# A change to a kernel

A Trainium2 kernel in raw Bass. Each change is traced through the code before it is run; then its result is given, and at the end why.

## The inputs

From the reference program:

~~~python
kernel_name = 'mk_decoder_preln_d1_seqx_r8_ec7f9f'
~~~

The reference program's inputs, by name, type and shape:

~~~text
x: float32 [32, 64, 256]
ctx_1024: float32 [32, 64, 128]
L0_attn_wq: float32 [256, 256]
L0_attn_wk: float32 [256, 256]
L0_attn_wv: float32 [256, 256]
L0_attn_wo: float32 [256, 256]
L0_attn_gq: float32 [256]
L0_attn_gk: float32 [256]
L0_attn_gv: float32 [256]
L0_attn_go: float32 [256]
L0_xattn_Wq: float32 [256, 2048]
L0_xattn_Wk: float32 [128, 2048]
L0_xattn_Wv: float32 [128, 2048]
L0_xattn_Wo: float32 [2048, 256]
L0_xattn_gq: float32 [128]
L0_xattn_gk: float32 [128]
L0_ffn_router_w: float32 [8, 256]
L0_ffn_gate_w: float32 [8, 688, 256]
L0_ffn_up_w: float32 [8, 688, 256]
L0_ffn_down_w: float32 [8, 256, 688]
~~~

## The kernel

This version passes the check below. Parts that the changes do not touch are left out, as marked.

~~~python
import concourse.bass as bass
from concourse import mybir
from contextlib import ExitStack
import math
F32 = mybir.dt.float32
F16 = mybir.dt.float16
BF16 = mybir.dt.bfloat16
I32 = mybir.dt.int32
U32 = mybir.dt.uint32
U16 = mybir.dt.uint16
ALU = mybir.AluOpType
ACT = mybir.ActivationFunctionType
AX = mybir.AxisListType
B, S, C = 32, 64, 256
P = 128
NT = B * S // P
NCH = C // P
H1, D1 = 16, 16
# ... lines 19 to 23 left out
IDENT, ONES, BEFORE, CONSTS = 0, 128, 256, 384
# ... lines 25 to 27 left out
        self.engine, self.semaphore, self.count = engine, semaphore, 0
# ... lines 29 to 43 left out
W_UP = 64.0
NE, FF = 8, 688
FT = -(-FF // P)
FL = FF - (FT - 1) * P
GUC, DC = 2 * NCH * FF, FT * C
EC = GUC + DC
# ... lines 50 to 52 left out
NG, GT = 4, 4
# ... lines 54 to 56 left out
VW = D1 + 1
NSPLIT = 10
SPLIT = H2 * D2 // 2
def need(engine, semaphore, count):
    if count > 0:
        engine.wait_ge(semaphore, count)
def attention(nc, sem, dram, x_sb, cst, ao, hT, wq, wk, wvo, cT, ck):
    ctx = ExitStack()
    sb = lambda n, s, d: ctx.enter_context(nc.sbuf_tensor(n, s, d))
    pb = lambda n, s, d: ctx.enter_context(nc.psum_tensor(n, s, d))
    with ctx:
# ... lines 68 to 76 left out
        identh = sb("identh", [P, P], F16)
# ... lines 78 to 90 left out
        kd = sb("kd", [P, P], F32)
        dk = [sb(f"dk{i}", [P, P], F32) for i in range(2)]
        q_f = [sb(f"q_f{i}", [P, NM, P], F32) for i in range(2)]
        k_f = [sb(f"k_f{i}", [P, NM, P], F32) for i in range(2)]
# ... lines 95 to 101 stand in the diff
        junk = sb("junk", [P, C], F32)
        ssq = sb("ssq", [P, NPAIRS, 2], F32)
        ln_o = sb("ln_o", [P, NPAIRS, 2], F32)
        rms_o = sb("rms_o", [P, NPAIRS, 2], F32)
# ... lines 106 to 116 left out
        hp = sb("hp", [P, 2, 2, C], F16)
        wvT_raw = sb("wvT_raw", [P, H2, CC], F32)
        raw = [sb(f"a_raw{i}", [P, SPLIT], F32) for i in range(2)]
        wo2_raw = ao
        ss = pb("bank_s", [P, 2, 512], F32)
        pt, qb, kb, g0, g1, g2 = (pb("bank_" + n, [P, 512], F32) for n in ("pt", "q", "k", "g0", "g1", "g2"))
# ... lines 123 to 128 stand in the diff
        wabs_ready, wsum_ready, w_rounded, w_ready = (sem("a_" + n) for n in ("wabs_ready", "wsum_ready", "w_rounded", "w_ready"))
        u_done, sc_done, yq_done, z_done, kd_done, t_done, zT_done = (sem("a_" + n) for n in ("u_done", "sc_done", "yq_done", "z_done", "kd_done", "t_done", "zT_done"))
        q_done, k_done, v_done, qf_done, kf_done, vb_done = (sem("a_" + n) for n in ("q_done", "k_done", "v_done", "qf_done", "kf_done", "vb_done"))
        rows_done, s_done, mx_done, sub_done, exp_done, p_done, pT_done, o_done, rden_done, ao_done = (
            sem("a_" + n) for n in ("rows_done", "s_done", "mx_done", "sub_done", "exp_done", "p_done", "pT_done", "o_done", "rden_done", "ao_done"))
        ug_done, sq_done, rms_done, so_done, yo_done, zo_done, zt_done, zoT_done, wo_done = (
            sem("a_" + n) for n in ("ug_done", "sq_done", "rms_done", "so_done", "yo_done", "zo_done", "zt_done", "zoT_done", "wo_done"))
        x_done, st_done, rs_done, h_done, hh_done, hl_done, ht_done, hT_done = (
            sem("a_" + n) for n in ("x_done", "st_done", "rs_done", "h_done", "hh_done", "hl_done", "ht_done", "hT_done"))
        high_done, up_done, low_done, vo_done, vo_high, vo_low = (sem("a_" + n) for n in ("high_done", "up_done", "low_done", "vo_done", "vo_high", "vo_low"))
        half = SPLIT
        splits = [(dram["wq2"][k * P:(k + 1) * P, i * half:(i + 1) * half], wq[:, 0, k, i * half:(i + 1) * half], wq[:, 1, k, i * half:(i + 1) * half], W_UP, 1) for k in range(NCH) for i in range(2)]
        splits += [(dram["wk2"][:, i * half:(i + 1) * half], wk[:, 0, i * half:(i + 1) * half], wk[:, 1, i * half:(i + 1) * half], W_UP, 1) for i in range(2)]
        splits += [(dram["ctxT"][:, i * half:(i + 1) * half], cT[:, 2 * i:2 * i + 2, 0], cT[:, 2 * i:2 * i + 2, 1], CTX_UP, 2) for i in range(2)]
        splits += [(dram["ctx"][:, i * half:(i + 1) * half], ck[:, 0, 4 * i:4 * i + 4, :], ck[:, 1, 4 * i:4 * i + 4, :], CTX_UP, 4) for i in range(2)]
        steps = range(-4, NT + 7)
        def tile(i):
            return 0 <= i < NT
        def pair(t, lag):
            j, rest = divmod(t - lag, 2)
            return j if rest == 0 and 0 <= j < NPAIRS else None
# ... lines 150 to 153 left out
        with nc.Block() as block:
            @block.sync
            def _(sp_):
                xv = dram["x"].rearrange("(t a) s c -> (a s) t c", a=2)
                for i in range(4):
# ... lines 159 to 170 stand in the diff
                pool.wait_ge(in_c, 16)
                def key_scale(i):
                    pool.wait_ge(sc_done, 2 * i + 2)
                    need(pool, t_done, i)
                    nc.gpsimd.tensor_scalar(kd[:, :], cst[:, IDENT:IDENT + P], deq[:, i, 1:2], None, ALU.mult).then_inc(kd_done, 1)
                def gained(j):
                    pool.wait_ge(ao_done, 2 * j + 2)
                    need(pool, zo_done, j)
                    nc.gpsimd.tensor_tensor(ug[:, :, :], ao2[j % 2][:, :, :], gains[:, 3, :].unsqueeze(1).to_broadcast([P, 2, C]), ALU.mult).then_inc(ug_done, 1)
                def h_low(j):
# ... lines 181 to 188 stand in the diff
                        gained(pair(t, 2))
                    if pair(t, 7) is not None:
                        h_low(pair(t, 7))
                    if tile(t + 4):
                        key_scale(t + 4)
                    if t % 2 and 0 <= (t + 3) // 2 < NSPLIT:
                        split_low((t + 3) // 2)
            @block.scalar
            def _(act):
# ... lines 198 to 208 left out
                nc.scalar.activation(ln[:, 1, :], rms2[:, :], ACT.Ln, bias=cst[:, CONSTS + 1:CONSTS + 2]).then_inc(norm_ready, 1)
# ... lines 210 to 223 left out
                def turned(i):
                    act.wait_ge(t_done, i + 1)
                    need(act, k_done, i - 1)
                    need(act, v_done, i - 1)
                    nc.scalar.copy(zT[i % 2][:, :, :].rearrange("p j n -> p (j n)"), g0[:, :].bitcast(BF16)[:, 0:QKV * C]).then_inc(zT_done, 1)
                    need(act, kf_done, i - 1)
                    nc.scalar.copy(dk[i % 2][:, :], g0[:, 3 * P:4 * P]).then_inc(zT_done, 1)
                def query(i):
                    act.wait_ge(q_done, i + 1)
                    need(act, s_done, i - 1)
                    nc.scalar.copy(q_f[i % 2][:, :, :].rearrange("p m n -> p (m n)"), qb[:, :]).then_inc(qf_done, 1)
                def value(i):
                    act.wait_ge(v_done, i + 1)
                    need(act, o_done, i - 2)
                    nc.scalar.activation(vb[i % 3][:, :, 0:D1], g2[:, 0:C].rearrange("p (h d) -> p h d", d=D1), ACT.Identity, scale=deq[:, i, 2:3]).then_inc(vb_done, 1)
                def exponent(i):
                    act.wait_ge(sub_done, i + 1)
                    nc.scalar.activation(sp[i % 2][:, :, :], sp[i % 2][:, :, :], ACT.Exp, scale=deq[:, i, 0:1]).then_inc(exp_done, 1)
# ... lines 242 to 248 stand in the diff
                        need(act, sq_done, 2 * j + a)
                        nc.scalar.activation(junk[:, :], ao2[j % 2][:, a, :], ACT.Square, accum_out=ssq[:, j, a:a + 1]).then_inc(sq_done, 1)
                    act.wait_ge(sq_done, 2 * j + 2)
                    links.link(nc.scalar.activation(ln_o[:, j, :], ssq[:, j, :], ACT.Ln, scale=1.0 / C, bias=cst[:, CONSTS + 1:CONSTS + 2]))
# ... lines 253 to 258 left out
                def turned_out(j):
                    act.wait_ge(zt_done, j + 1)
                    need(act, wo_done, j)
                    nc.scalar.copy(zoT[:, :, :, :].rearrange("p a k n -> p (a k n)"), g0[:, :].bitcast(BF16)[:, 0:2 * C]).then_inc(zoT_done, 1)
                def second_norm(j):
                    act.wait_ge(st_done, 2 * j + 2)
                    links.link(nc.scalar.activation(ln_h[:, j, :], mv_o[:, j, :, 1], ACT.Ln, bias=cst[:, CONSTS:CONSTS + 1]))
                    nc.scalar.activation(rstd_h[:, j, :], ln_h[:, j, :], ACT.Exp, scale=-0.5, bias=cst[:, CONSTS + 6:CONSTS + 7]).then_inc(rs_done, 1)
                def h_high(j):
# ... lines 268 to 279 stand in the diff
                for t in steps:
                    if pair(t, 2) is not None:
                        squares(pair(t, 2))
                    if pair(t, 4) is not None:
# ... lines 284 to 289 stand in the diff
                        quantise(t + 4)
                    if tile(t):
                        turned_probs(t, 1)
                    if tile(t + 2):
# ... lines 294 to 300 left out
                    if pair(t, 3) is not None:
                        quantise_out(pair(t, 3))
                    if t % 2 and 0 <= (t + 3) // 2 < NSPLIT:
                        split_high((t + 3) // 2)
                    if pair(t, 6) is not None:
# ... lines 306 to 308 left out
            def _(dve):
# ... lines 310 to 313 left out
                nc.vector.tensor_copy(ident16[:, :], cst[:, IDENT:IDENT + P]).then_inc(id_ready, 1)
                nc.vector.tensor_copy(identh[:, :], cst[:, IDENT:IDENT + P]).then_inc(id_ready, 1)
# ... lines 316 to 363 left out
                def shifted(i):
# ... lines 365 to 369 left out
                    nc.vector.tensor_tensor(sp[i % 2][:, :, :], scores, mx[i % 2][:, :].unsqueeze(2).to_broadcast([P, H1, S]), ALU.subtract).then_inc(sub_done, 1)
                def outputs(i):
                    j = i // 2
                    dve.wait_ge(o_done, i + 1)
# ... lines 374 to 377 left out
                    nc.vector.tensor_tensor(ao2[j % 2][:, i % 2, :].rearrange("p (h d) -> p h d", d=D1), o_heads[:, :, 0:D1],
                                            rden[:, :].unsqueeze(2).to_broadcast([P, H1, D1]), ALU.mult).then_inc(ao_done, 1)
# ... lines 380 to 392 left out
                def residual(j):
                    dve.wait_ge(wo_done, j + 1)
                    dve.wait_ge(so_done, 2 * j + 2)
                    for a in range(2):
                        nc.vector.scalar_tensor_tensor(out=x_sb[:, 2 * j + a, :], in0=g2[:, a * C:(a + 1) * C], scalar=deq_o[:, j, a:a + 1],
# ... lines 398 to 405 left out
                def hidden(j):
                    dve.wait_ge(rs_done, j + 1)
                    dve.wait_ge(st_done, 2 * j + 2)
                    need(dve, hh_done, j)
# ... lines 410 to 420 stand in the diff
                                                   in1=wvo[:, 0, 2 * n:2 * n + 2, :].rearrange("p h o -> p (h o)"), op0=ALU.mult, op1=ALU.subtract).then_inc(vo_low, 1)
                for t in steps:
                    if tile(t + 4):
# ... lines 424 to 431 stand in the diff
                        shifted(t + 1)
                    if tile(t + 2):
                        keys(t + 2)
                    if pair(t, 3) is not None:
                        out_scale(pair(t, 3))
                    if pair(t, 6) is not None:
# ... lines 438 to 442 left out
                    if pair(t, 3) is not None:
                        out_integers(pair(t, 3))
                    if pair(t, 6) is not None:
                        hidden(pair(t, 6))
            @block.tensor
            def _(pe):
                pe.wait_ge(in_c, 16)
                pe.wait_ge(wabs_ready, 4)
                nc.tensor.matmul(g0[:, 0:4], cst[:, ONES:ONES + P], w_abs[:, :], start=True, stop=True).then_inc(wsum_ready, 1)
                pe.wait_ge(id_ready, 2)
                pe.wait_ge(w_ready, 2 * NCH + 1)
# ... lines 454 to 463 stand in the diff
                    pe.wait_ge(kf_done, i + 1)
                    need(pe, sub_done, i)
                    for j in range(HPR):
                        rows = slice(32 * j, 32 * j + 32)
                        if j >= 2:
                            pe.wait_ge(rows_done, i * 2 + j - 1)
                        for m in range(NM):
                            for b in range(2):
                                n = j // 2 * NM + m
                                last = nc.tensor.matmul(ss[S * b:S * b + S, j % 2, n * S:(n + 1) * S], q_f[i % 2][rows, m, b * S:b * S + S],
                                                        k_f[i % 2][rows, m, b * S:b * S + S], start=True, stop=True)
# ... lines 475 to 486 left out
                def values(t, i):
                    need(pe, vb_done, i)
                    need(pe, x_done, 2 * passed(t, 5))
                    need(pe, hT_done, passed(t, 8))
                    for k in range(NCH):
                        last = nc.tensor.matmul(g2[:, 0:C], zT[i % 2][:, 2 * NCH + k, :], w_int[:, k, :], start=(k == 0), stop=(k == NCH - 1))
                    last.then_inc(v_done, 1)
                def turn(t, i):
                    pe.wait_ge(z_done, i + 1)
                    pe.wait_ge(kd_done, i + 1)
                    need(pe, zT_done, 2 * i)
                    need(pe, zoT_done, passed(t, 4))
                    for n in range(QKV * NCH):
                        nc.tensor.transpose(g0[:, :].bitcast(BF16)[:, n * P:(n + 1) * P], z[:, n * P:(n + 1) * P], ident16[:, :])
                    nc.tensor.matmul(g0[:, 3 * P:4 * P], cst[:, ONES:ONES + P], kd[:, :], start=True, stop=True).then_inc(t_done, 1)
                def outputs(t, i):
                    pe.wait_ge(pT_done, 2 * i + 2)
# ... lines 504 to 513 stand in the diff
                    need(pe, zT_done, 2 * tiles(t + 3))
                    need(pe, zoT_done, j)
                    for a in range(2):
                        for k in range(NCH):
# ... lines 518 to 520 left out
                def project_out(t, j):
                    pe.wait_ge(zoT_done, j + 1)
                    need(pe, vb_done, tiles(t + 2))
                    need(pe, hT_done, passed(t - 1, 8))
                    for a in range(2):
                        for k in range(NCH):
                            last = nc.tensor.matmul(g2[:, a * C:(a + 1) * C], zoT[:, a, k, :], w_int[:, NCH + k, :], start=(k == 0), stop=(k == NCH - 1))
                    last.then_inc(wo_done, 1)
                def turn_hidden(t, j):
# ... lines 530 to 537 left out
                    last.then_inc(ht_done, 1)
# ... lines 539 to 569 left out
NPAIR = NG * NU
NHEAD = NG * H2
AHEAD = NU + 1
# ... lines 573 to 576 left out
def cross_attention(nc, sem, over, dram, x_sb, cst, ao, hT, wq, wk, wvo, cT, ck):
    ctx = ExitStack()
    sb = lambda n, s, d: ctx.enter_context(nc.sbuf_tensor(n, s, d))
    pb = lambda n, s, d: ctx.enter_context(nc.psum_tensor(n, s, d))
    with ctx:
# ... lines 582 to 596 left out
        pT = sb("x_pT", [P, 2, 2, 2, P], F16)
# ... lines 598 to 604 left out
        g_in, g_ready = sem("x_gains_in"), sem("x_gain_ready")
        q_done, k_done, sq_done, ss_done, hq_done, lq_done, hk_done, lk_done = (sem("x_" + n) for n in ("q_done", "k_done", "sq_done", "ss_done", "hq_done", "lq_done", "hk_done", "lk_done"))
        log_done, kc_done, kc_saved, turned, rq_done, rqk_done = (sem("x_" + n) for n in ("log_done", "kc_done", "kc_saved", "turned", "rq_done", "rqk_done"))
        rk_in = [sem(f"x_rk_in{u}") for u in range(NU)]
        s_done, s_read, mx_done, sub_done, exp_done, sum_done, den_done, rden_done = (sem("x_" + n) for n in ("s_done", "s_read", "mx_done", "sub_done", "exp_done", "sum_done", "den_done", "rden_done"))
        pf_done, ph_done, pl_done, t_done, pT_done = (sem("x_" + n) for n in ("pf_done", "ph_done", "pl_done", "t_done", "pT_done"))
        o_done, oh_done, ol_done, acc_done, x_done = (sem("x_" + n) for n in ("o_done", "oh_done", "ol_done", "acc_done", "x_done"))
# ... lines 612 to 614 left out
        raw_in, pair_out = [sem(f"x_raw_in{i}") for i in range(2)], [sem(f"x_pair_out{i}") for i in range(2)]
        high_done, up_done, low_even, low_odd = sem("x_pair_high"), sem("x_piece_up"), sem("x_low_even"), sem("x_low_odd")
        steps = range(-AHEAD, NPAIR + 1)
# ... lines 618 to 623 left out
        def raw(i):
# ... lines 625 to 631 left out
        def pair(n):
            return 0 <= n < NPAIR
# ... lines 634 to 645 left out
        with nc.Block() as block:
            @block.sync
            def _(sp):
                sp.dma_start(gains[:, 0:1], dram["gq2"].rearrange("(p a) -> p a", a=1)).then_inc(g_in, 16)
                sp.dma_start(gains[:, 1:2], dram["gk2"].rearrange("(p a) -> p a", a=1)).then_inc(g_in, 16)
                def piece_load(i):
                    if i == early:
                        sp.wait_ge(q_done, H2)
                        sp.wait_ge(k_done, H2)
                    sp.dma_start(raw(i), dram["wx"][:, i * PIECE:(i + 1) * PIECE]).then_inc(raw_in[i % 2], 16)
                def piece_save(i):
                    sp.wait_ge(low_odd if i % 2 else low_even, i // 2 + 1)
                    sp.dma_start(dram["w_hl"][:, :, i * PIECE:(i + 1) * PIECE].rearrange("l p n -> p l n"), halves(i)).then_inc(pair_out[i % 2], 16)
                    if piece(i + 2):
                        piece_load(i + 2)
                def key_norms(b):
                    g, first = b * HB // H2, b * HB % H2
                    sp.wait_ge(kc_done, b + 1)
# ... lines 664 to 666 left out
                    sp.wait_ge(kc_saved, (b + 1) * GT * 16)
                    if g:
                        sp.wait_ge(s_read, (b * HB - H2 + HB) // 2)
                    if b == 1:
                        for r in range(2):
                            sp.wait_ge(pair_out[r], early // 2 * 16)
                    for u in range(first // 2, (first + HB) // 2):
                        for w in range(2):
                            sp.dma_start(rec_k[w * S:w * S + S, 2 * u:2 * u + 2, :].rearrange("p h c -> p (h c)"),
                                         dram["key_norms"][g % 2, w, 2 * u:2 * u + 2].rearrange("h t s -> (h t s)").partition_broadcast(S)).then_inc(rk_in[u], 16)
# ... lines 677 to 684 left out
                for r in range(2):
                    sp.wait_ge(pair_out[r], (NPIECE + 1 - r) // 2 * 16)
            @block.gpsimd
            def _(pool):
# ... lines 689 to 695 left out
                def quotient(n):
# ... lines 697 to 700 left out
                    nc.gpsimd.tensor_tensor(pf[:, :, :], sc[n % 2][:, :, :], rden[n % 2][:, :].unsqueeze(2).to_broadcast([P, 2 * GT, S]), ALU.mult).then_inc(pf_done, 1)
# ... lines 702 to 705 left out
                def piece_low(i):
                    pool.wait_ge(high_done, i + 1)
                    nc.gpsimd.tensor_scalar(raw(i), raw(i), W_UP, None, ALU.mult).then_inc(up_done, 1)
                    pool.wait_ge(up_done, i // 2 + 1)
                    nc.gpsimd.tensor_tensor(halves(i)[:, 1, :], raw(i), halves(i)[:, 0, :], ALU.subtract).then_inc(low_odd, 1)
# ... lines 711 to 731 left out
            def _(act):
                def query(h):
# ... lines 734 to 737 left out
                    nc.scalar.copy(q_hl[:, 0, slot(h), :], bank_q).then_inc(hq_done, 1)
# ... lines 739 to 903 left out
            def _(pe):
# ... lines 905 to 933 left out
                def scores(n):
# ... lines 935 to 945 left out
                    for e in range(2):
                        h = slot(2 * n + e)
                        for t in range(GT):
                            for j, (a, c) in enumerate(TERMS):
                                for b in range(2):
                                    at = slice(t * P + b * S, t * P + b * S + S)
                                    last = nc.tensor.matmul(bank[b * S:b * S + S, e * RW + t * S:e * RW + t * S + S], q_hl[:, a, h, at], k_hl[:, c, h, at], start=(j == 0), stop=(j == 2))
                    last.then_inc(s_done, 1)
                def turn_p(n):
# ... lines 955 to 959 left out
                    for e in range(2):
                        for l in range(2):
                            for a in range(2):
                                at = (e * 2 + l) * 2 + a
                                last = nc.tensor.transpose(bank_s[:, :].bitcast(F16)[:, at * P:(at + 1) * P], p_hl[n % 2][:, l, e * RW + a * P:e * RW + (a + 1) * P], identh[:, :])
                    last.then_inc(t_done, 1)
                def attend(h):
# ... lines 967 to 975 left out
                    for a in range(2):
                        for b in range(2):
                            for j, (l, m) in enumerate(TERMS):
                                for half in range(2):
                                    rows = slice(half * S, half * S + S)
                                    at = (2 * a + b) * S
# ... lines 982 to 984 left out
                def project_out(h):
# ... lines 986 to 989 left out
                    for t in range(GT):
                        at = (t % 2 * 2 + t // 2) * P
# ... lines 992 to 1040 left out
FH = FF // 2
HID_UP = 16.0
NCHUNK = 4
# ... lines 1044 to 1048 left out
PICKH = COL + P
def experts(nc, sem, dram, x_sb, cst, ao, arena, out):
    ctx = ExitStack()
    sb = lambda n, s, d: ctx.enter_context(nc.sbuf_tensor(n, s, d))
    pb = lambda n, s, d: ctx.enter_context(nc.psum_tensor(n, s, d))
    EIDX, SIDX = CONSTS + 8, CONSTS + 8 + NE
    TE = NT * NE
    with ctx:
# ... lines 1057 to 1061 left out
        NJ = TOP * NT
# ... lines 1063 to 1098 left out
        at = [sb(f"f_at{i}", [P, 1], U32) for i in range(2)]
# ... lines 1100 to 1112 left out
        s = {n: sem("f_" + n) for n in names}
        rows_arrived = [sem(f"f_rows_in{i}") for i in range(2)]
        w_in = [sem(f"f_w_in{i}") for i in range(2)]
        to_ready = sem("f_to_ready")
        y_saved = [sem(f"f_y_saved{i}") for i in range(2)]
# ... lines 1118 to 1130 left out
        with nc.Block() as block:
            @block.sync
            def _(sp):
                sp.dma_start(dram["token_out"][0:NT * P, :].rearrange("(t p) c -> p t c", p=P), x_sb[:, :, :]).then_inc(s["x_saved"], 16)
                sp.dma_start(wr[:, :, :], dram["wr"].rearrange("p (k e) -> p k e", k=NCH)).then_inc(s["wr_in"], 16)
                for e in range(NE):
                    if e == 3:
                        sp.wait_ge(s["h_saved"], 32)
                        sp.wait_ge(s["routed"], 1)
                    sp.dma_start(wgu[:, e, :].rearrange("p (l n) -> p l n", l=2), dram["w_hl"][:, :, e * EC:e * EC + GUC].rearrange("l p n -> p l n")).then_inc(w_in[e % 2], 16)
                    at = e * EC + GUC
                    tail = (FT - 1) * C
                    sp.dma_start(wd[:, e, 0:tail], dram["w_hl"][0, :, at:at + tail]).then_inc(w_in[e % 2], 16)
                    sp.dma_start(wd[:, e, DC:2 * DC], dram["w_hl"][1, :, at:at + DC]).then_inc(w_in[e % 2], 16)
                    for l in range(2):
                        sp.dma_start(wd[l * S:l * S + S, e, tail:DC], dram["w_hl"][l, 0:S, at + tail:at + DC]).then_inc(w_in[e % 2], 16)
                    if e:
                        sp.wait_ge(w_in[(e - 1) % 2], ((e - 1) // 2 + 1) * 80)
                        sp.sem_inc(s["experts_in"], 1)
                sp.wait_ge(w_in[(NE - 1) % 2], NE // 2 * 80)
                sp.sem_inc(s["experts_in"], 1)
                for r in range(2):
                    sp.wait_ge(y_saved[r], 16 * ((NSLOT + 1 - r) // 2))
                for c in range(NCHUNK):
                    part = slice(c * NT * P // NCHUNK, (c + 1) * NT * P // NCHUNK)
                    sp.dma_start(out.rearrange("b s c -> (b s) c")[part, :], dram["token_out"][part, :]).then_inc(s["out_saved"], 16)
                sp.wait_ge(s["out_saved"], 16 * NCHUNK)
            @block.gpsimd
            def _(pool):
# ... lines 1160 to 1163 left out
                def slot(n, r):
                    if slot_there(n, 1):
                        if later(n):
                            pool.wait_ge(s["x_turned"], n)
                        nc.gpsimd.tensor_copy(at[r ^ 1][:, :], from_all[:, bass.ds(n + 1, 1)]).then_inc(s["at_set"], 1)
                        pool.wait_ge(s["at_set"], n * 2 + 3)
                        nc.gpsimd.tensor_tensor(spent[:, :], zero[:, 0:1], zero[:, 0:1], ALU.add).then_inc(s["at_set"], 1)
                        nc.gpsimd.indirect_dma_start(out=rows_in[r ^ 1][:, :], out_offset=None, in_=dram["h_rows"],
                                                     in_offset=bass.IndirectOffsetOnAxis(ap=at[r ^ 1][:, 0:1], axis=0)).then_inc(rows_arrived[r ^ 1], 16)
# ... lines 1173 to 1185 left out
            def _(act):
                act.wait_ge(s["stats_ready"], 1)
                nc.scalar.activation(root[:, :], mv[:, :, 1], ACT.Sqrt, bias=cst[:, CONSTS:CONSTS + 1]).then_inc(s["roots_ready"], 1)
                for u in range(NT // 2):
                    act.wait_ge(s["t_done"], u + 1)
                    nc.scalar.copy(hTf[u % 2][:, :, :, :].rearrange("p a k n -> p (a k n)"), ps[u % 2][:, :]).then_inc(s["t_copied"], 1)
                    nc.scalar.copy(hp[:, 2 * u:2 * u + 2, 0:C], ao[:, 2 * u:2 * u + 2, :]).then_inc(s["hh_ready"], 1)
# ... lines 1193 to 1197 left out
                def slot(n, r):
# ... lines 1199 to 1205 left out
                    if slot_there(n, -1):
                        act.wait_ge(s["hid_turned"], n * 2 - 1)
                        nc.scalar.copy(hidT[r ^ 1][:, 0].rearrange("p a n -> p (a n)"), ps[2][:, :].bitcast(F16)[:, 0:FT * P]).then_inc(s["hT_high"], 1)
                    if slot_there(n, 1):
                        act.wait_ge(s["x_turned"], n + 2)
                        nc.scalar.copy(xT[r ^ 1][:, :, :], ps[0][:, :].bitcast(F16)[:, 0:4 * P].rearrange("p (j n) -> p j n", n=P)).then_inc(s["xT_ready"], 1)
                    if slot_there(n):
# ... lines 1213 to 1215 left out
                        nc.scalar.copy(hid_hl[:, 0, 0:FF], hid[:, :]).then_inc(s["hh_high"], 1)
                        nc.scalar.copy(hid_hl[:, 0, FT * P - S:FT * P - S + FL], hid[:, FF - FL:]).then_inc(s["hh_tail"], 1)
                    if slot_there(n, -2):
                        act.wait_ge(s["y_done"], n - 1)
# ... lines 1220 to 1225 stand in the diff
                c = Chain(dve, s["step"])
                nc.vector.tensor_copy(identh[:, :], cst[:, IDENT:IDENT + P]).then_inc(s["id_ready"], 1)
                token_stats(nc, c, x_sb, stats, mv)
                dve.sem_inc(s["stats_ready"], 1)
# ... lines 1230 to 1240 left out
                number = cst[:, EIDX:EIDX + NE].unsqueeze(1).to_broadcast([P, NT, NE])
# ... lines 1242 to 1288 left out
                nc.vector.tensor_scalar(names_of[:, :, 0, :], hits, cst[:, TOK:TOK + 1], None, ALU.mult).then_inc(s["names_ready"], 1)
                nc.vector.tensor_tensor(names_of[:, :, 1, :], hits, cst[:, TILE:TILE + NJ].unsqueeze(2).to_broadcast([P, NJ, NSLOT]), ALU.mult).then_inc(s["names_ready"], 1)
                dve.wait_ge(s["hl_ready"], NT // 2)
                rows_at = row_of[:, :, :].rearrange("p j t -> p (j t)")
                for k in range(4):
                    part = slice(k * NJ // 4, (k + 1) * NJ // 4)
                    nc.vector.tensor_tensor(place_of[:, part, :], cst[:, COL:COL + P].unsqueeze(1).to_broadcast([P, NJ // 4, P]),
                                            rows_at[:, part].unsqueeze(2).to_broadcast([P, NJ // 4, P]), ALU.is_equal).then_inc(s["places_ready"], 1)
# ... lines 1297 to 1314 left out
                dve.wait_ge(s["shared"], 1)
# ... lines 1316 to 1320 left out
                def slot(n, r):
# ... lines 1322 to 1326 left out
                    if slot_there(n, -1):
                        dve.wait_ge(s["hid_turned"], n * 2)
                        nc.vector.tensor_copy(hidT[r ^ 1][:, 1].rearrange("p a n -> p (a n)"), ps[3][:, :].bitcast(F16)[:, 0:FT * P]).then_inc(s["hT_low"], 1)
# ... lines 1330 to 1334 left out
            def _(pe):
# ... lines 1336 to 1355 left out
                nc.tensor.matmul(ps[3][:, 0:TE], cst[:, BEFORE:BEFORE + P], mask, start=True, stop=True)
                nc.tensor.matmul(ps[3][:, TE:2 * TE], cst[:, ONES:ONES + P], mask, start=True, stop=True).then_inc(s["sums_done"], 1)
# ... lines 1358 to 1365 left out
                pe.wait_ge(s["zeroed"], 2)
                def shares():
                    pe.wait_ge(s["shares_ready"], 3)
                    pe.wait_ge(s["named"], 2)
# ... lines 1370 to 1375 stand in the diff
                    pe.wait_ge(s["experts_in"], e + 1)
                    pe.wait_ge(s["xT_ready"], n + 1)
                    if later(n):
                        pe.wait_ge(s["hid_done"], n)
                    for g, bank in ((0, psg), (1, psu)):
                        for c in range(2):
                            terms = [(k, a, b) for k in range(NCH) for a, b in ((0, 0), (0, 1), (1, 0))]
                            for j, (k, a, b) in enumerate(terms):
                                at = ((a * 2 + g) * NCH + k) * FF + c * FH
                                last = nc.tensor.matmul(bank[:, c * 512:c * 512 + FH], xT[r][:, b * NCH + k, :], wgu[:, bass.ds(e, 1), at:at + FH].rearrange("p a n -> p (a n)"),
                                                        start=(j == 0), stop=(j == len(terms) - 1))
                    last.then_inc(s["gu_done"], 1)
                def down(r, n):
# ... lines 1389 to 1393 left out
                    for f in range(FT):
                        terms = ((0, 0), (0, 1), (1, 0)) if f < FT - 1 else ((0, 0), (1, 0))
                        for a, b in terms:
                            rows = P if f < FT - 1 or a == 0 else FL
                            at = (b * FT + f) * C
# ... lines 1399 to 1401 left out
                def slot(n, r):
                    if slot_there(n):
                        gate_up(r, n)
                    if slot_there(n, -1):
# ... lines 1406 to 1410 left out
                        for a in range(2):
                            for f in range(FT):
                                last = nc.tensor.transpose(ps[2 + a][:, :].bitcast(F16)[:, f * P:(f + 1) * P], hid_hl[:, a, f * P:(f + 1) * P], identh[:, :])
                            last.then_inc(s["hid_turned"], 1)
                    if slot_there(n, 1):
# ... lines 1416 to 1418 left out
                        for k in range(2 * NCH):
                            last = nc.tensor.transpose(ps[0][:, :].bitcast(F16)[:, k * P:(k + 1) * P], rows_in[r ^ 1][:, k * P:(k + 1) * P], identh[:, :])
                        last.then_inc(s["x_turned"], 1)
                    if slot_there(n, -2):
# ... lines 1423 to 1430 stand in the diff
    parts = [p == m, p >= 0 * m, p < m]
    c = np.concatenate([np.asarray(x, np.float32) for x in parts], axis=1)
    values = np.tile(np.array([LN_EPS, 1e-6, -MAGIC, 0, 0, MAGIC, np.log(H_UP), 0], np.float32), (P, 1))
    numbers = np.tile(np.concatenate([np.arange(NE), np.arange(NSLOT)]).astype(np.float32), (P, 1))
    tiles = np.tile(np.arange(TOP * NT).astype(np.float32), (P, 1))
# ... lines 1436 to 1438 left out
def decoder(nc, dram, out):
    ctx = ExitStack()
    with ctx:
        sem = lambda n: ctx.enter_context(nc.semaphore(n))
        sb = lambda n, s, d: ctx.enter_context(nc.sbuf_tensor(n, s, d))
        x_sb = sb("x_sb", [P, NT, C], F32)
        cst = sb("cst", [P, PICKH + 64], F32)
# ... lines 1446 to 1452 left out
        hT = arena[:, 0:half].bitcast(F16).rearrange("p (g j n) -> p g j n", g=NG, j=2 * NCH)
        wq = arena[:, half:2 * half].bitcast(F16).rearrange("p (l k n) -> p l k n", l=2, k=NCH)
        wvo = arena[:, 2 * half:].bitcast(F16).rearrange("p (l h n) -> p l h n", l=2, h=H2)
        with nc.sbuf_tensor("wk", [P, 2, H2 * D2], F16) as wk, nc.sbuf_tensor("cT", [P, NG, 2, GN], F16) as cT, nc.sbuf_tensor("ck", [P, 2, NT // 2, 2 * CC], F16) as ck:
            attention(nc, attention_sem, dram, x_sb, cst, ao, hT, wq, wk, wvo, cT, ck)
            cross_attention(nc, sem, attention_sems, dram, x_sb, cst, ao, hT, wq, wk, wvo, cT, ck)
        experts(nc, sem, dram, x_sb, cst, ao, arena, out)
_OUTS = [((32, 64, 256), "float32")]
def kernel(**inputs):
# ... lines 1462 to 1487 left out
    for name, v in lay.items():
        arrays[f"in_{name}"] = v
        dram[name] = nc.dram_tensor(f"in_{name}", v.shape, _mybir.dt.from_np(v.dtype), kind="ExternalInput").ap()
    out = nc.dram_tensor("out_0_dram", _OUTS[0][0], _mybir.dt.from_np(np.dtype(_OUTS[0][1])), kind="ExternalOutput").ap()
    for name, shape, kind in (("w_hl", (2, P, NE * EC), np.float16), ("h_rows", (NT * P, 2 * C), np.float16), ("key_norms", (2, 2, H2, GT, S), np.float32), ("token_out", ((NT + 1) * P, C), np.float32)):
        dram[name] = nc.dram_tensor(name, shape, _mybir.dt.from_np(np.dtype(kind)), kind="Internal").ap()
# ... lines 1494 to 1496 left out
~~~

## The check

Each version is built for the chip and then run in the instruction-level simulator with its race detector on. The run must end, and the outputs must be finite and agree with the reference within bounds. A version can fail by a data race, a semaphore race, a deadlock, NaN or inf, wrong values, a read of memory that it has not written, or a refusal by the build. The simulator fills memory that was never written with NaN and refuses most reads of bytes that still belong to an earlier tile.

## Change 1, to the kernel above

~~~diff
--- before.py
+++ after.py
@@ -95,7 +95,8 @@
         vb = [sb(f"vb{i}", [P, H1, VW], F32) for i in range(3)]
         sp = [sb(f"sp{i}", [P, H1, S], F32) for i in range(2)]
         mx = [sb(f"mx{i}", [P, H1], F32) for i in range(2)]
-        pT = sb("pT", [P, H1, S], F32)
+        vs = [sb(f"vs{i}", [P, H1, VW], F32) for i in range(2)]
+        pT = sb("pT", [P, H1 // 2, P], F32)
         rden = sb("rden", [P, H1], F32)
         ao2 = [sb(f"ao2_{i}", [P, 2, C], F32) for i in range(2)]
         ug = sb("ug", [P, 2, C], F32)
@@ -123,6 +124,7 @@
         o_heads = g1[:, 0:H1 * VW].rearrange("p (h d) -> p h d", d=VW)
         in_x = [sem(f"x_loaded{i}") for i in range(4)]
         raw_in = [sem(f"a_raw_in{i}") for i in range(2)]
+        vs_in, even_done = [sem(f"a_vs_in{i}") for i in range(2)], sem("a_even_done")
         in_w, in_c, in_g, in_vo = sem("w_loaded"), sem("const_loaded"), sem("g_loaded"), sem("wv_wo_loaded")
         step, act_step = sem("a_dve_step"), sem("a_act_step")
         id_ready, pad_zero, stats_ready, norm_ready, floor_ready = (sem("a_" + n) for n in ("id_ready", "pad_zero", "stats_ready", "norm_ready", "floor_ready"))
@@ -159,12 +161,24 @@
                     sp_.dma_start(x_sb[:, 4 * i:4 * i + 4, :], xv[:, 4 * i:4 * i + 4, :]).then_inc(in_x[i], 16)
                     if i == 0:
                         sp_.dma_start(cst[:, :], dram["consts"]).then_inc(in_c, 16)
-                for n in range(NSPLIT):
+                def load_piece(n):
                     need(sp_, low_done, n - 1)
                     sp_.dma_start(raw[n % 2][:, :], splits[n][0]).then_inc(raw_in[n % 2], 16)
+                for n in range(2):
+                    load_piece(n)
                     if n == 1:
                         sp_.dma_start(wvT_raw[:, :, :], dram["wvT"].rearrange("d (h c) -> d h c", c=CC)).then_inc(in_vo, 16)
                         sp_.dma_start(wo2_raw[:, :, :], dram["wo2"].rearrange("(h d) o -> d h o", d=D2)).then_inc(in_vo, 16)
+                def swapped_values(i):
+                    sp_.wait_ge(vb_done, i + 1)
+                    need(sp_, o_done, i - 1)
+                    for b in range(2):
+                        sp_.dma_start(vs[i % 2][S * b:S * b + S, :, :], vb[i % 3][S - S * b:P - S * b, :, :]).then_inc(vs_in[i % 2], 16)
+                for t in steps:
+                    if t % 2 and 2 <= (t + 3) // 2 < NSPLIT:
+                        load_piece((t + 3) // 2)
+                    if tile(t + 2):
+                        swapped_values(t + 2)
             @block.gpsimd
             def _(pool):
                 nc.gpsimd.memset(w_pad[:, :, :, 1, :], 0.0).then_inc(pad_zero, 1)
@@ -181,8 +195,10 @@
                     pool.wait_ge(hh_done, j + 1)
                     nc.gpsimd.tensor_tensor(hp[:, :, 1, :], h[:, :, :], hp[:, :, 0, :], ALU.subtract).then_inc(hl_done, 1)
                 def split_low(n):
+                    pool.wait_ge(high_done, n + 1)
+                    parts = splits[n][4]
+                    nc.gpsimd.tensor_scalar(raw[n % 2][:, :], raw[n % 2][:, :], splits[n][3], None, ALU.mult).then_inc(up_done, 1)
                     pool.wait_ge(up_done, n + 1)
-                    parts = splits[n][4]
                     nc.gpsimd.tensor_tensor(splits[n][2], raw[n % 2][:, :].rearrange("p (a n) -> p a n", a=parts) if parts > 1 else raw[n % 2][:, :], splits[n][1], ALU.subtract).then_inc(low_done, 1)
                 for t in steps:
                     if pair(t, 2) is not None:
@@ -242,7 +258,7 @@
                 def turned_probs(i, part):
                     act.wait_ge(p_done, 2 * i + part + 1)
                     need(act, o_done, i)
-                    nc.scalar.copy(pT[:, 8 * part:8 * part + 8, :].rearrange("p h n -> p (h n)"), pt[:, :]).then_inc(pT_done, 1)
+                    nc.scalar.copy(pT[:, 4 * part:4 * part + 4, :].rearrange("p h n -> p (h n)"), pt[:, :]).then_inc(pT_done, 1)
                 def squares(j):
                     act.wait_ge(ao_done, 2 * j + 2)
                     for a in range(2):
@@ -268,12 +284,16 @@
                     act.wait_ge(h_done, 2 * j + 2)
                     need(act, ht_done, j)
                     nc.scalar.copy(hp[:, :, 0, :], h[:, :, :]).then_inc(hh_done, 1)
+                def turned_hidden(j):
+                    act.wait_ge(ht_done, j + 1)
+                    at = j % 2 * 2 * P
+                    nc.scalar.copy(hT[:, j // 2, :, at:at + 2 * P].rearrange("p j (a n) -> p a j n", a=2),
+                                   g2[:, :].bitcast(F16).rearrange("p (a j n) -> p a j n", a=2, n=P)).then_inc(hT_done, 1)
                 def split_high(n):
                     act.wait_ge(raw_in[n % 2], (n // 2 + 1) * 16)
                     src, high, low, up, parts = splits[n]
                     part = raw[n % 2][:, :].rearrange("p (a n) -> p a n", a=parts) if parts > 1 else raw[n % 2][:, :]
                     nc.scalar.mul(high, part, up).then_inc(high_done, 1)
-                    nc.scalar.mul(part, part, up).then_inc(up_done, 1)
                 def value_high(n):
                     act.wait_ge(vo_done, n + 1)
                     nc.scalar.mul(wvo[:, 0, 2 * n:2 * n + 2, :], g1[:, :].rearrange("p (h o) -> p h o", h=2), W_UP).then_inc(vo_high, 1)
@@ -284,6 +304,8 @@
                         turned_out(pair(t, 4))
                     if tile(t):
                         turned_probs(t, 0)
+                    if pair(t, 8) is not None:
+                        turned_hidden(pair(t, 8))
                     if pair(t, 2) is not None:
                         value_high(pair(t, 2))
                     if tile(t + 4):
@@ -410,11 +432,6 @@
                     need(dve, hl_done, j)
                     for a in range(2):
                         nc.vector.tensor_scalar(h[:, a, :], x_sb[:, 2 * j + a, :], mv_o[:, j, a, 0:1], rstd_h[:, j, a:a + 1], ALU.subtract, ALU.mult).then_inc(h_done, 1)
-                def turned_hidden(j):
-                    dve.wait_ge(ht_done, j + 1)
-                    at = j % 2 * 2 * P
-                    nc.vector.tensor_copy(hT[:, j // 2, :, at:at + 2 * P].rearrange("p j (a n) -> p a j n", a=2),
-                                          g2[:, :].bitcast(F16).rearrange("p (a j n) -> p a j n", a=2, n=P)).then_inc(hT_done, 1)
                 def value_low(n):
                     dve.wait_ge(vo_high, n + 1)
                     nc.vector.scalar_tensor_tensor(out=wvo[:, 1, 2 * n:2 * n + 2, :].rearrange("p h o -> p (h o)"), in0=g1[:, :], scalar=W_UP,
@@ -424,8 +441,6 @@
                         front(t + 4)
                     if pair(t, 5) is not None:
                         residual(pair(t, 5))
-                    if pair(t, 8) is not None:
-                        turned_hidden(pair(t, 8))
                     if pair(t, 2) is not None:
                         value_low(pair(t, 2))
                     if tile(t + 1):
@@ -454,10 +469,8 @@
                 def turn_probs(i, part):
                     pe.wait_ge(exp_done, i + 1)
                     need(pe, pT_done, 2 * i + part)
-                    for n in range(8):
-                        for b in range(2):
-                            rows = slice(S * b, S * b + S)
-                            last = nc.tensor.matmul(pt[rows, n * S:(n + 1) * S], sp[i % 2][rows, 8 * part + n, :], cst[rows, IDENT + S * b:IDENT + S * b + S], start=True, stop=True)
+                    for n in range(4):
+                        last = nc.tensor.transpose(pt[:, n * P:(n + 1) * P], sp[i % 2][:, 8 * part + 2 * n:8 * part + 2 * n + 2, :].rearrange("p h s -> p (h s)"), cst[:, IDENT:IDENT + P])
                     last.then_inc(p_done, 1)
                 def scores(i):
                     pe.wait_ge(qf_done, i + 1)
@@ -504,10 +517,17 @@
                     pe.wait_ge(vb_done, i + 1)
                     need(pe, ao_done, i)
                     need(pe, vo_low, passed(t, 2))
-                    for n in range(H1):
-                        for b in range(2):
-                            rows = slice(S * b, S * b + S)
-                            last = nc.tensor.matmul(g1[rows, n * VW:(n + 1) * VW], pT[rows, n, :], vb[i % 3][rows, n, :], start=True, stop=True)
+                    pe.wait_ge(vs_in[i % 2], (i // 2 + 1) * 32)
+                    for side in range(2):
+                        rows = slice(side * S, side * S + S)
+                        if side:
+                            pe.wait_ge(even_done, i + 1)
+                        for n in range(side, H1, 2):
+                            for b in range(2):
+                                v = vb[i % 3] if b == side else vs[i % 2]
+                                last = nc.tensor.matmul(g1[S * b:S * b + S, n * VW:(n + 1) * VW], pT[rows, n // 2, S * b:S * b + S], v[rows, n, :], start=True, stop=True)
+                        if not side:
+                            last.then_inc(even_done, 1)
                     last.then_inc(o_done, 1)
                 def turn_out(t, j):
                     pe.wait_ge(zo_done, j + 1)
@@ -1220,6 +1240,7 @@
                         if later(n, 3):
                             act.wait_ge(y_saved[r], (n - 2 - r) * 8)
                         nc.scalar.activation(y[r][:, :], ps[1][:, 0:C], ACT.Copy, scale=factor[:, bass.ds(n - 2, 1)]).then_inc(s["y_ready"], 1)
+                act.wait_ge(s["shared"], 1)
                 slot_rounds(act, slot, NSLOT + 1)
             @block.vector
             def _(dve):
@@ -1370,6 +1391,7 @@
                     for a in range(NJ):
                         last = nc.tensor.matmul(ps[2][:, 128:128 + 3 * NSLOT], place_of[:, a, :], shares_of[:, a].rearrange("p v n -> p (v n)"), start=(a == 0), stop=(a == NJ - 1))
                     last.then_inc(s["shared"], 1)
+                shares()
                 expert_of = {}
                 def gate_up(r, n):
                     e = expert_of[n] = pe.value_load(slot_e[0:1, n:n + 1], min_val=0, max_val=NE - 1)
@@ -1423,8 +1445,6 @@
                         down(r, n - 2)
                 for n in range(-1, NSLOT + 2):
                     slot(n, n % 2)
-                    if n == 0:
-                        shares()
 def constants():
     import numpy as np
     p, m = np.arange(P)[:, None], np.arange(P)[None, :]
~~~

### Trace

1. Hunks in order.
- Buffers: adds `vs[0..1]` [128,16,17] F32; `pT` becomes [128,8,128] F32, same bytes.
- Semaphores: adds `vs_in[0..1]`, `even_done`.
- Sync queue: `load_piece(0..1)` up front, pieces 2..9 inside `steps`; `swapped_values` copies `vb[i % 3]` to `vs[i % 2]` by DMA, halves swapped.
- Pool `split_low`: scales `raw` in place, increments `up_done`, waits `high_done`.
- ACT `turned_probs`: writes `pT[:, 4*part:4*part+4, :]`.
- ACT gains `turned_hidden` (g2 to `hT`, `hT_done`); `split_high` loses its second mul.
- ACT loop calls `turned_hidden` after `turned_probs(t, 0)`.
- DVE loses `turned_hidden` and its call (two hunks), with the wait on `ht_done`.
- PE `turn_probs`: four fp32 transposes into `pt`.
- PE `outputs`: two sides into g1, waits `vs_in`, `even_done`.
- Experts ACT: waits `s["shared"]` before `slot_rounds`.
- Experts PE: `shares()` moves ahead of the slot loop (two hunks).

2. Values of `turn_probs` and `outputs`. The input `sp[:, 8*part+2n : +2, :]` is [128 queries, (h s)=128]. Its transpose has partition h*64+s and column = query, filling `pt[:, n*128:(n+1)*128]`, 512 columns for n=0..3. After the copy, `pT[p, m, q]` holds head 2m + p//64, key p%64. For side 0, n=0,2,..,14: `pT[0:64, n//2, 64b:64b+64]` is head n, queries of sequence b. For b=0 `vb[0:64]` is sequence 0; for b=1 `vs[0:64]` = `vb[64:128]` (DMA b=0: source `S-0:P-0`). For side 1, b=0: `vs[64:128]` = `vb[0:64]` (DMA b=1: `0:64`); b=1: `vb[64:128]`. Every pairing is right. Output columns reach 16*17=272 of 512.

3. Legality. The transpose reads fp32 from SBUF and writes fp32 PSUM; the Trainium skill, PSUM page, says transposes write the input dtype uncast. Both operands of each `outputs` matmul start at `rows`, 0 or 64; output starts at 0 or 64. The `vs` DMA is SBUF to SBUF, same dtype, contiguous 272 elements on 64 partitions. Pool's `tensor_scalar` touches SBUF only. The ACT copy reads PSUM as F16 and writes SBUF.

4. Row tiles in g1. The Trainium skill, PSUM page, says different row tiles may not write one bank at once. Side 0 is row tile 0, side 1 row tile 64, separated by `pe.wait_ge(even_done, i + 1)`, incremented on the last side-0 matmul. `last` is rebound in side 1 before `then_inc(o_done, 1)`. The next tile's side 0 waits `need(pe, ao_done, i)`, which follows `o_done`. Each matmul is `start=True, stop=True`, so nothing accumulates.

5. `vs` and `vs_in`. Read after write: tile 0 waits 32 on `vs_in[0]`, tile 2 waits 64, tile 15 waits 256 on `vs_in[1]`. Can tile i+2's increments fill tile i's count? `swapped_values(i+2)` needs `o_done >= i+1`, raised by `outputs(i)` after its wait, so they cannot. The same line frees `vs[i % 2]`: `o_done >= i-1` means `outputs(i-2)` finished. The source is guarded by `vb_done >= i+1`. Its overwrite: `value(i+3)` writes `vb[i % 3]` after `need(act, o_done, i + 1)`, and `outputs(i)` waited the full `vs_in` count, so the DMA read is over. The ones column at index 16 is copied along; its writer is left out. `value` is on ACT, so the order of that writer before the new DMA read cannot be shown.

6. Deadlock on the sync queue? Order: t=-2 swap(0); t=-1 swap(1); t=0 swap(2); t=1 load(2), swap(3); t=2 swap(4); t=3 load(3), swap(5); t=13 load(8), swap(15); t=15 load(9). `t % 2` with t=-3,-1 gives pieces 0,1, excluded by `2 <=`.
- swap(t+2) needs `o_done >= t+1`, so `outputs(t)`, PE step t, since `turned_probs(t, ·)` is ACT step t. It also needs `value(t+2)`, called near `tile(t + 2)` in the left-out lines.
- load(n), n=(t+3)//2, needs `low_done >= n-1`, which is `split_low(n-2)` at pool step t-4, long done.
- load(2) sits behind swap(2), which needs `outputs(0)` and `value(2)`, both step 0. ACT consumes it in `split_high(2)` late in step 1. `outputs(0)` needs `pT_done >= 2` from ACT step 0 and `vs_in[0]` from swap(0). No cycle.
- load(3) at t=3 follows swap(4), needing `outputs(2)` and `value(4)` of step 2; `split_high(3)` is at ACT step 3. Every dependence points to the same or an earlier step.
The PE step loop is left out.

7. `raw` and the split. Pool writes `raw[n % 2]` after `high_done >= n+1`, so ACT's read is complete and, through ACT's `raw_in` wait, the load too. `pool.wait_ge(up_done, n + 1)` orders scale before subtract; only Pool now increments `up_done`, once per piece. The reload waits `low_done >= n-1`, after both Pool accesses. `raw_in[n % 2]`: load n+2 needs `low_done >= n+1`, after ACT's wait for piece n. Values: high = raw*up rounded, low = raw*up - high, unchanged.

8. `turned_hidden` on ACT. j=0 at t=8, j=7 at t=22, the last of `range(-4, 23)`. It waits `ht_done >= j+1`. Of PE's later g2 writers, `values` and `project_out` wait `hT_done`, counted once per j as before. Cycle test: `values(t, ·)` needs `hT_done >= passed(t, 8)`; ACT reaches the copy after `squares`, `turned_out` and `turned_probs(t, 0)` of step t, which need `ao_done`, `zt_done`, `p_done`; `passed` and the PE order are left out, so no cycle is shown. ACT's `value` wait on `v_done` comes later in the step, after the copy.
Bank collision with DVE's `residual` on g2, once ordered by the DVE queue? At t=8: `residual(0)` ran at t=5, `residual(1)` at t=7, `residual(2)` at t=9. `project_out` waits `hT_done >= passed(t-1, 8)` before writing g2, and `residual` waits `wo_done`, so a later residual follows the copy. An earlier residual precedes PE's transposes into g2 through `turn_hidden`'s waits, which are left out. DVE lost its `ht_done` wait; `h` is guarded by `hh_done`, `hl_done`, and `hp[:, :, 0]` by `need(act, ht_done, j)`. Pool's write of `hp[:, :, 1]` follows `hh_done`.

9. `shares()` first. It needs `shares_ready >= 3` and `named >= 2`. DVE waits `s["shared"]` before its slots, so its producers precede that wait and need no DVE slot work. PE previously ran slots -1 and 0 first. `gate_up(0)` waited `xT_ready`, from ACT; ACT now waits `shared`, and PE raises it before any slot, so there is no cycle. `shares` writes `ps[2][:, 128:]`; the next ps[2] writer is the hidden transpose in slot n=1, after `gate_up(0)` output has passed through ACT and DVE slot code, which DVE enters after the lines behind `shared`. Those waits and the earlier ps[2] readers are left out. `named >= 2` has unseen producers. The ACT wait only adds order.

10. Weighing. Indices, counts and slot reuse close on printed lines; no fault is certain or shown. SBUF growth is 2176 bytes and three semaphores, with totals not formable. The riskiest new access is the DMA read of `vb[i % 3]` and write of `vs[i % 2]`, closed by `need(sp_, o_done, i - 1)`, `pe.wait_ge(vs_in[i % 2], (i // 2 + 1) * 32)` and `need(act, o_done, i - 2)`. Open on unseen lines: the ones column, g2 order and ps[2]. The forecast is a pass.

Verdict before the run: it passes the check (chance of passing: 66 in 100).

### Result

The version passed the check.

## Why change 1 passed

A near version failed with a data race:

~~~text
PsumBankConflict: PSUM bank conflict (core 0): PE WRITE(bank_g1) and the earlier PE WRITE(bank_g1) both use PSUM bank 6, partitions 0-31, and nothing orders them: the earlier instruction is PE instruction #156 and engine PE is only synchronized with PE instructions through #130. PSUM collision: two Tensor Engine matmuls from different row tiles (stationary operands at SBUF partitions 0 and 64, tiling mode 64x64) write the same PSUM bank quadrant (partitions 0-63 and 0-63) without ordering. The PE array runs different row tiles of one tiling mode concurrently; on trn2 this is NRT error 1004 (PSUM_COLLISION) at 4 or more fp32 columns per matmul and silently wrong sums at 1-2 columns.
[cut]
~~~

From that version to this one:

~~~diff
--- before.py
+++ after.py
@@ -125,5 +125,5 @@
         in_x = [sem(f"x_loaded{i}") for i in range(4)]
         raw_in = [sem(f"a_raw_in{i}") for i in range(2)]
-        vs_in = [sem(f"a_vs_in{i}") for i in range(2)]
+        vs_in, even_done = [sem(f"a_vs_in{i}") for i in range(2)], sem("a_even_done")
         in_w, in_c, in_g, in_vo = sem("w_loaded"), sem("const_loaded"), sem("g_loaded"), sem("wv_wo_loaded")
         step, act_step = sem("a_dve_step"), sem("a_act_step")
@@ -519,9 +519,14 @@
                     need(pe, vo_low, passed(t, 2))
                     pe.wait_ge(vs_in[i % 2], (i // 2 + 1) * 32)
-                    for n in range(H1):
-                        rows = slice(n % 2 * S, n % 2 * S + S)
-                        for b in range(2):
-                            v = vb[i % 3] if b == n % 2 else vs[i % 2]
-                            last = nc.tensor.matmul(g1[S * b:S * b + S, n * VW:(n + 1) * VW], pT[rows, n // 2, S * b:S * b + S], v[rows, n, :], start=True, stop=True)
+                    for side in range(2):
+                        rows = slice(side * S, side * S + S)
+                        if side:
+                            pe.wait_ge(even_done, i + 1)
+                        for n in range(side, H1, 2):
+                            for b in range(2):
+                                v = vb[i % 3] if b == side else vs[i % 2]
+                                last = nc.tensor.matmul(g1[S * b:S * b + S, n * VW:(n + 1) * VW], pT[rows, n // 2, S * b:S * b + S], v[rows, n, :], start=True, stop=True)
+                        if not side:
+                            last.then_inc(even_done, 1)
                     last.then_inc(o_done, 1)
                 def turn_out(t, j):
~~~

The easiest place to break was the rewritten `outputs` on PE. The transposes in `turn_probs` leave even heads on partitions 0-63 of `pT` and odd heads on 64-127. The stationary operand `pT[rows, n // 2, S * b:S * b + S]` therefore starts at partition 0 or 64, two row tiles. Both tiles write `g1[0:64]` and `g1[64:128]` of one bank.

The near version alternated `rows = slice(n % 2 * S, ...)` inside one loop, with queue order only. The message names that case: operands "at SBUF partitions 0 and 64" writing partitions "0-63 and 0-63". The pair is an even head and an odd head with `b = 0`. The rule stands in the message and in the Trainium skill, PSUM page: different row tiles of one tiling mode may not write one bank × quadrant at once, and software must order them. These matmuls are 17 columns wide, above the 4 at which trn2 raises error 1004 (not run on a chip).

The passing version groups heads by `side`. It puts `then_inc(even_done, 1)` on the last side-0 matmul and `pe.wait_ge(even_done, i + 1)` before side 1. The next tile's side 0 waits `need(pe, ao_done, i)`, which follows `o_done`. In the kernel before the change, `g1[rows]` matched the operand rows, so the two row tiles wrote different quadrants.

The trace in hindsight. Step 4 decided it: it cited the row-tile rule and closed it with `pe.wait_ge(even_done, i + 1)`, the line the near version lacked. Step 5 closed the `vs` reuse, and its counts 32, 64 and 256 hold.

Step 10 is right on "SBUF growth is 2176 bytes": each `vs` tile is 16 × 17 × 4 = 1088 bytes per partition, and two make 2176. 

Steps 5 (ones column), 6 (PE step loop), 8 (g2 order, `passed`) and 9 (`ps[2]`, `named`) rested on left-out lines. The pass settles those doubts for the simulator run only. Step 10 ranked the `vs` DMA above the g1 row tiles, where the near version failed.

To carry over. When a change makes matmuls of one tiling mode with operands at different start partitions (row tiles) write the same PSUM bank and partitions, check that between the groups PE has an explicit drain or a wait that covers the last matmul of the first group, such as one on a semaphore incremented on that matmul. PE queue order does not separate them.
